# A change to a kernel

A Trainium2 kernel in raw Bass. Each change is traced through the code before it is run; then its result is given, and at the end why.

## The reference

~~~python
import numpy as np
import jax
import jax.numpy as jnp
def _softmax(x, axis=-1):
    return jax.nn.softmax(x, axis=axis)
def _gelu(x):
    return jax.nn.gelu(x, approximate=True)
def _silu(x):
    return jax.nn.silu(x)
def _sigmoid(x):
    return jax.nn.sigmoid(x)
def _layernorm(x, axis=-1, eps=1e-05):
    m = jnp.mean(x, axis=axis, keepdims=True)
    v = jnp.var(x, axis=axis, keepdims=True)
    return (x - m) / jnp.sqrt(v + eps)
def _scatter_add(tgt, idx, src, axis=0):
    return tgt.at[idx].add(src)
def _segment_sum(src, seg, n):
    return jax.ops.segment_sum(src, seg, n)
kernel_name = 'mk_flamingo_gated_d1_seqx_r2_9d30e7'
def setup_inputs(seed: int=0):
    np.random.seed(seed)
    _w = jnp.asarray
    def _rec_inputs():
        import jax
        import jax.numpy as jnp
        _rk = jax.random.key(seed)
        x = 0.5 + 0.2887 * jax.random.normal(jax.random.fold_in(_rk, 1), (4, 1024, 1024), jnp.float32)
        _lenS = 1024 - jax.random.randint(jax.random.fold_in(_rk, 7), (4,), 0, max(1, 1024 // 4) + 1, jnp.int32)
        _lenS2 = 1024 - jax.random.randint(jax.random.fold_in(_rk, 8), (4,), 0, max(1, 1024 // 4) + 1, jnp.int32)
        _ctx_512P = jax.random.normal(jax.random.fold_in(_rk, 11), (4, 16, 256), jnp.float32)
        _ctx_512c = jax.random.dirichlet(jax.random.fold_in(_rk, 511), 0.3 * jnp.ones((16,), jnp.float32), (4, 1024))
        _ctx_512t = jnp.einsum('bsk,bkd->bsd', _ctx_512c, _ctx_512P)
        _ctx_512t = _ctx_512t * jax.lax.rsqrt(jnp.mean(jnp.square(_ctx_512t)) + 1e-12) * 0.953939
        ctx_512 = 7.22013e-05 + 1.00017 * (_ctx_512t + 0.3 * jax.random.normal(jax.random.fold_in(_rk, 611), (4, 1024, 256), jnp.float32))
        _g = jax.random.normal(jax.random.fold_in(_rk, 9001), (2, 1), jnp.float32)
        _g = jnp.sign(_g) * jnp.maximum(jnp.abs(_g), 1.0) + (_g == 0) * 1.0
        g_xattn = _g[0]
        g_ffn = _g[1]
        return (x, ctx_512, g_xattn, g_ffn)
    x, ctx_512, g_xattn, g_ffn = _rec_inputs()
    def _L0_xattn_setup():
        import jax, jax.numpy as jnp
        import numpy as np
        P_ASEM = 0.6
        key = jax.random.key(seed)
        k1, k2, k3 = jax.random.split(key, 3)
        B, N, D = (8, 1024, 256)
        x = jax.random.normal(k1, (B, N, D), dtype=jnp.float32)
        adj = jax.random.uniform(k2, (B, N, N), dtype=jnp.float32)
        bound = 1.0 / np.sqrt(2 * D)
        W = jax.random.uniform(k3, (1, 2 * D), dtype=jnp.float32, minval=-bound, maxval=bound)
        b = jnp.zeros((1,), dtype=jnp.float32)
        return {'x': x, 'adj': adj, 'W': W, 'b': b}
    _L0_xattn_all = _L0_xattn_setup()
    _L0_xattn_in = {k: v for k, v in _L0_xattn_all.items() if k in ('W', 'b')}
    del _L0_xattn_all
    def _L0_ffn_setup():
        import jax, jax.numpy as jnp
        import numpy as np
        B, S, H, E = (4, 1024, 1024, 8)
        key = jax.random.key(seed)
        k_x, k_wg, k_w, k_b = jax.random.split(key, 4)
        x = jax.random.normal(k_x, (B, S, H), dtype=jnp.float32)
        wg = jax.random.normal(k_wg, (H, E), dtype=jnp.float32) * (1.0 / np.sqrt(H))
        W = jax.random.normal(k_w, (E, H, H), dtype=jnp.float32) * (1.0 / np.sqrt(H))
        b = jax.random.normal(k_b, (E, H), dtype=jnp.float32) * 0.01
        return {'x': x, 'wg': wg, 'W': W, 'b': b}
    _L0_ffn_all = _L0_ffn_setup()
    _L0_ffn_in = {k: v for k, v in _L0_ffn_all.items() if k in ('wg', 'W', 'b')}
    del _L0_ffn_all
    return {'x': x, 'ctx_512': ctx_512, 'g_xattn': g_xattn, 'g_ffn': g_ffn, 'L0_xattn_W': _L0_xattn_in['W'], 'L0_xattn_b': _L0_xattn_in['b'], 'L0_ffn_wg': _L0_ffn_in['wg'], 'L0_ffn_W': _L0_ffn_in['W'], 'L0_ffn_b': _L0_ffn_in['b']}
def reference(x, ctx_512, g_xattn, g_ffn, L0_xattn_W, L0_xattn_b, L0_ffn_wg, L0_ffn_W, L0_ffn_b):
    import jax
    import jax.numpy as jnp
    def _L0_xattn_ref(x, adj, W, b):
        import jax, jax.numpy as jnp
        import numpy as np
        P_ASEM = 0.6
        D = x.shape[-1]
        Wi = W[:, :D]
        Wj = W[:, D:]
        si = jnp.einsum('bnd,d->bn', x, Wi[0])
        sj = jnp.einsum('bnd,d->bn', x, Wj[0])
        xij = jax.nn.sigmoid(si[:, :, None] + sj[:, None, :] + b[0])
        return P_ASEM * xij + (1.0 - P_ASEM) * adj
    def _L0_ffn_ref(x, wg, W, b):
        import jax, jax.numpy as jnp
        import numpy as np
        B, S, H, E = (4, 1024, 1024, 8)
        Bv, Sv, Hv = x.shape
        Ev = W.shape[0]
        xt = x.reshape(-1, Hv)
        logits = xt @ wg
        probs = jax.nn.softmax(logits, axis=-1)
        idx = jnp.argmax(probs, axis=-1)
        gate = jnp.take_along_axis(probs, idx[:, None], axis=1)
        onehot = jax.nn.one_hot(idx, Ev, dtype=x.dtype)
        expert_out = jnp.einsum('nh,eoh->neo', xt, W) + b[None, :, :]
        combine = onehot * gate
        out = jnp.einsum('ne,neo->no', combine, expert_out)
        return out.reshape(Bv, Sv, Hv)
    x = x + jnp.tanh(g_xattn[0]) * _L0_xattn_ref(ctx_512, _layernorm(x, axis=-1), L0_xattn_W, L0_xattn_b)
    x = x + jnp.tanh(g_ffn[0]) * _L0_ffn_ref(_layernorm(x, axis=-1), L0_ffn_wg, L0_ffn_W, L0_ffn_b)
    return x
_drawn_inputs = setup_inputs
def setup_inputs(seed=0):
    import zlib
    import numpy as np
    out = dict(_drawn_inputs(seed))
    spreads = {}
    factors = {'L0_ffn_b': 8.0}
    for name, (base, spread) in spreads.items():
        noise = np.random.default_rng([zlib.crc32(name.encode()), seed]).standard_normal(out[name].shape)
        drawn = base * np.exp(spread * noise) if base else spread * noise
        out[name] = jnp.asarray(drawn.astype(out[name].dtype))
    for name, factor in factors.items():
        out[name] = (out[name] * factor).astype(out[name].dtype)
    return out
~~~

## The kernel

This version passes the check below. Parts that the changes do not touch are left out, as marked.

~~~python
from contextlib import ExitStack
import numpy as np
import concourse.bass as bass
from concourse import mybir
P = 128
F32 = mybir.dt.float32
F32R = mybir.dt.float32r
BF16 = mybir.dt.bfloat16
U32 = mybir.dt.uint32
I32 = mybir.dt.int32
ALU = mybir.AluOpType
ACT = mybir.ActivationFunctionType
AX = mybir.AxisListType
MIX = 0.6
EPS = 1e-5
def build(nc, x, ctx, g_xattn, g_ffn, mix_w, mix_b, wg, W, bias, out):
    B, S, H = x.shape
    D = ctx.shape[2]
    E = W.shape[0]
    N = B * S
    T = N // P
    K = H // P
    DC = D // P
    TB = S // P
    RING = 4
    assert (K, TB, DC) == (8, 8, 2) and T % RING == 0
    SLOTS = (N + E * (P - 1)) // P + 1
    assert SLOTS % RING == 0
    TAB = SLOTS + RING
    HALF = 512
    KH = K // 2
    G = 2 * K
    WP = 4
    NOBODY = 2 * N
    META = 4
    CG = 4
    NCG = T // CG
# ... lines 38 to 40 left out
    x1_rows = nc.dram_tensor("x1_rows", [N, H], F32, kind="Internal").ap()
    x1_t = x1_rows.rearrange("(b p c) h -> b c p h", b=B, c=TB)
    tok_rows = nc.dram_tensor("tok_rows", [N, META], F32, kind="Internal").ap()
    def tile_of(rows, t):
        return rows[bass.ds(t // TB, 1), bass.ds(t % TB, 1)].rearrange("b c p h -> (b c p) h")
    def group_of(rows, g):
        return rows[bass.ds(g // 2, 1), bass.ds(g % 2, 1)].rearrange("b a p h -> (b a p) h")
    w_blocks = W.rearrange("e (j p) h -> e j p h", p=P)
    st = ExitStack()
    with st:
        def sb(name, shape, dt=F32, where=st):
            return where.enter_context(nc.sbuf_tensor(name, shape, dt))
        def sem(name):
            return st.enter_context(nc.semaphore(name))
# ... lines 55 to 66 left out
            ctx_in = sb("ctx_in", [P, 2, CG * D], F32, zone1)
            ctx_tr = sb("ctx_tr", [P, CG, DC, P], F32, zone1)
            x1_tr = sb("x1_tr", [P, 2, K, P], F32, zone1)
# ... lines 70 to 77 left out
        with zone2:
# ... lines 79 to 81 left out
                x1 = sb("x1", [P, RING, H], F32, tiles_zone)
# ... lines 83 to 89 left out
            def sa(name, shape, dt=F32):
                return sb(name, shape, dt, zone2)
            ones = sa("ones", [P, P])
            ones_bf = sa("ones_bf", [P, P], BF16)
            rank_f = sa("rank_f", [P, P])
            rank_w = sa("rank_w", [P, P], BF16)
            wcol = sa("wcol", [P, 2 * DC])
            wj_bc = sa("wj_bc", [P, DC, P])
            gates = sa("gates", [P, 3])
            th = sa("th", [P, 2])
            c_sig = sa("c_sig", [P, 1])
            c_ln = sa("c_ln", [P, 1])
            half_b = sa("half_b", [P, 1])
            minus_half = sa("minus_half", [P, T])
            wg_sb = sa("wg_sb", [P, K, E])
            wg_mean = sa("wg_mean", [P, E])
            wg_c = sa("wg_c", [P, K, E])
            ln_raw = sa("ln_raw", [P, RING, 2, 6])
            ln_mv = sa("ln_mv", [P, RING, 2])
            ln_rs = sa("ln_rs", [P, RING, 4])
            ln_b = sa("ln_b", [P, RING])
            x1_raw = sa("x1_raw", [P, RING, 2, 6])
            si = sa("si", [P, T])
            lgt = sa("lgt", [E, 2, RING, P])
            mv_ring = sa("mv_ring", [P, RING, 2])
            x1_mv = sa("x1_mv", [P, T, 2])
            iota_lane = sa("iota_lane", [P, P])
            iota_slot = sa("iota_slot", [P, TAB])
            iota_full = sa("iota_full", [P, T])
# ... lines 119 to 145 left out
        bank = [st.enter_context(nc.psum_tensor(f"bank{i}", [P, HALF], F32)) for i in range(8)]
        out_ps = bank[0:2]
        xt_ps = bank[2:4]
        w_ps = bank[4:8]
        ctx_ps, sj_ps, lgt_ps, si_ps, mean_ps, lg_ps = bank[0:2], bank[4], bank[5], bank[6], bank[5], bank[7]
        rank_ps, total_ps = bank[0][:, 0:E * T], bank[0][:, E * T:2 * E * T]
        row_ps = bank[1]
        x_landed = [sem(f"x_landed{r}") for r in range(RING)]
        ctx_landed = [sem(f"ctx_landed{r}") for r in range(2)]
# ... lines 155 to 160 left out
        wcol_landed = sem("wcol_landed")
        wg_landed = sem("wg_landed")
# ... lines 163 to 169 left out
        tanh_ready = sem("tanh_ready")
        scales_ready = sem("scales_ready")
        wj_ready = sem("wj_ready")
        mean_ready = sem("mean_ready")
        wgc_ready = sem("wgc_ready")
        ctx_turned = sem("ctx_turned")
        ctx_copied = sem("ctx_copied")
        sj_summed = sem("sj_summed")
        sj_ready = sem("sj_ready")
        sig_ready = sem("sig_ready")
        raw_ready = sem("raw_ready")
        mv_ready = sem("mv_ready")
        lin_ready = sem("lin_ready")
        x1_ready = sem("x1_ready")
        raw1_ready = sem("raw1_ready")
        mv1_ready = sem("mv1_ready")
        mv_kept = sem("mv_kept")
        x1_turned = sem("x1_turned")
        x1_copied = sem("x1_copied")
        lgt_summed = sem("lgt_summed")
        lgt_copied = sem("lgt_copied")
        logits_ready = sem("logits_ready")
        iotas_ready = sem("iotas_ready")
        onehot_ready = sem("onehot_ready")
        less_max = sem("less_max")
        rstd_ready = sem("rstd_ready")
        scaled_ready = sem("scaled_ready")
        exp_ready = sem("exp_ready")
        gate_ready = sem("gate_ready")
# ... lines 199 to 216 left out
        LAST = T // RING - 1
        CTX_LOOPS = NCG - 2
        Q = T // 4
        W0_FIRST, W0_SECOND = 2, 4
        @block.sync
        def _(sp):
            for g in range(2):
                sp.dma_start(ctx_in[:, g, :], group_of(ctx_t, g)).then_inc(ctx_landed[g], 16)
            sp.dma_start(gates[:, 0:1], g_xattn.unsqueeze(0).to_broadcast([P, 1])).then_inc(gates_landed, 16)
            sp.dma_start(gates[:, 1:2], g_ffn.unsqueeze(0).to_broadcast([P, 1])).then_inc(gates_landed, 16)
            sp.dma_start(gates[:, 2:3], mix_b.unsqueeze(0).to_broadcast([P, 1])).then_inc(gates_landed, 16)
            with nc.allow_non_contiguous_dma(reason="512 weights, once, as columns"):
                sp.dma_start(wcol[:, :], mix_w.rearrange("a (c p) -> p (a c)", p=P)).then_inc(wcol_landed, 16)
            for r in range(RING):
                sp.dma_start(x_in[:, r, :], tile_of(x_t, r)).then_inc(x_landed[r], 16)
            sp.dma_start(wg_sb[:, :, :], wg.rearrange("(k p) e -> p k e", p=P)).then_inc(wg_landed, 16)
            sp.wait_ge(ctx_turned, 1)
            sp.dma_start(ctx_in[:, 0, :], group_of(ctx_t, 2)).then_inc(ctx_landed[0], 16)
            def tiles(i, ctx_par=None, more_x=True):
                for r in range(RING):
                    t = RING * i + r
                    sp.wait_ge(x1_ready, t + 1)
                    if more_x:
                        sp.dma_start(x_in[:, r, :], tile_of(x_t, t + RING)).then_inc(x_landed[r], 16)
                    sp.dma_start(tile_of(x1_t, t), x1[:, r, :]).then_inc(x1_stored[r], 16)
                    if r == 0 and ctx_par is not None:
                        sp.wait_ge(ctx_turned, i + 2)
                        sp.dma_start(ctx_in[:, ctx_par, :], group_of(ctx_t, i + 3)).then_inc(ctx_landed[ctx_par], 16)
                    if isinstance(i, int) and i >= LAST - 1:
                        j = RING * (i - LAST + 1) + r
                        sp.dma_start(w_raw[:, j, :], w_blocks[0, j]).then_inc(w_landed[j], 16)
            with sp.Fori(0, (NCG - 4) // 2) as ii:
                tiles(2 * ii, 1)
                tiles(2 * ii + 1, 0)
            tiles(NCG - 4, 1)
            for i in range(NCG - 3, LAST):
                tiles(i)
            tiles(LAST, more_x=False)
            sp.dma_start(bias_bc[:, 0, :], bias[0:1, :].to_broadcast([P, H])).then_inc(bias_landed, 16)
            sp.wait_ge(gate_ready, 1)
            sp.dma_start(tok_rows.rearrange("(b p c) m -> p b (c m)", b=B, c=TB),
                         tok[:, :, :].rearrange("p (b c) m -> p b (c m)", c=TB)).then_inc(tok_stored, 16)
            def load_weights(e):
                for j in range(K):
                    sp.wait_ge(w_turned, G * (e - 1) + 2 * j + 2)
                    sp.dma_start(w_raw[:, j, :], w_blocks[e, j]).then_inc(w_landed[j], 16)
            def load_bias(e):
                sp.wait_ge(w_lo_ready, G * e + 1)
                sp.dma_start(bias_bc[:, bass.ds(e % 2, 1), :].rearrange("p a h -> p (a h)"),
                             bias[bass.ds(e, 1), :].to_broadcast([P, H])).then_inc(bias_landed, 16)
            load_weights(1)
            with sp.Fori(1, E - 1) as e:
                load_bias(e)
                load_weights(e + 1)
            load_bias(E - 1)
        @block.gpsimd
        def _(pool):
            steps = [0]
            def link(ins):
                steps[0] += 1
                ins.then_inc(pool_step, 1)
                pool.wait_ge(pool_step, steps[0])
            nc.gpsimd.memset(minus_half[:, :], -0.5)
            link(nc.gpsimd.memset(ident[:, :], 0.0))
            link(nc.gpsimd.memset(ones[:, :], 1.0))
            link(nc.gpsimd.affine_select(out=ident[:, :], in_=ident[:, :], compare_op=ALU.not_equal, fill=1.0,
                                         base=0, pattern=[[-1, P]], channel_multiplier=1))
            nc.gpsimd.tensor_copy(ones_bf[:, :], ones[:, :])
            nc.gpsimd.memset(tok[:, :, :], 0.0)
            link(nc.gpsimd.affine_select(out=rank_f[:, :], in_=ones[:, :], compare_op=ALU.is_gt, fill=0.0,
                                         base=0, pattern=[[1, P]], channel_multiplier=-1))
            nc.gpsimd.tensor_scalar(rank_w[:, :], rank_f[:, :], -1.0, None, ALU.add).then_inc(masks_ready, 1)
            pool.wait_ge(scales_ready, 1)
            def settled(done, value):
                pool.wait_ge(done, value)
                pool.sem_inc(pool_passed, 1)
            def linear(t, r):
                first = steps[0] + 5 * t
                settled(mv_ready, t + 1)
                nc.gpsimd.tensor_scalar(ln_rs[:, r, 0:1], ln_mv[:, r, 1:2], EPS, None, ALU.add).then_inc(pool_step, 1)
                settled(pool_step, first + 1)
                nc.gpsimd.tensor_tensor(ln_rs[:, r, 1:2], ln_rs[:, r, 0:1], minus_half[:, 0:1],
                                        ALU.pow).then_inc(pool_step, 1)
                settled(pool_step, first + 2)
                nc.gpsimd.tensor_scalar(ln_rs[:, r, 2:3], ln_rs[:, r, 1:2], c_ln[:, 0:1], None,
                                        ALU.mult).then_inc(pool_step, 1)
                settled(pool_step, first + 3)
                nc.gpsimd.tensor_scalar(ln_rs[:, r, 3:4], ln_rs[:, r, 2:3], 1.0, None, ALU.add).then_inc(pool_step, 1)
                nc.gpsimd.tensor_scalar(ln_b[:, r:r + 1], ln_mv[:, r, 0:1], ln_rs[:, r, 2:3], -1.0,
                                        ALU.mult, ALU.mult).then_inc(pool_step, 1)
                settled(pool_step, first + 5)
                nc.gpsimd.tensor_scalar(x_in[:, r, :], x_in[:, r, :], ln_rs[:, r, 3:4], ln_b[:, r:r + 1],
                                        ALU.mult, ALU.add).then_inc(lin_ready, 1)
# ... lines 310 to 316 left out
                           allow_small_or_imprecise_dtypes=True)
            nc.gpsimd.iota(row[:, :].rearrange("p (b c) -> p b c", c=TB), [[S, B], [1, TB]], base=-NOBODY,
                           channel_multiplier=TB, allow_small_or_imprecise_dtypes=True).then_inc(iotas_ready, 1)
            with pool.Fori(0, T // RING) as i:
                for r in range(RING):
                    linear(RING * i + r, r)
            steps[0] += 5 * T
            pool.wait_ge(mv_kept, T // RING)
            link(nc.gpsimd.tensor_scalar(rstd[:, :], x1_mv[:, :, 1], EPS, None, ALU.add))
            link(nc.gpsimd.tensor_tensor(rstd[:, :], rstd[:, :], minus_half[:, :], ALU.pow))
            nc.gpsimd.tensor_copy(tok[:, :, 1], rstd[:, :])
            link(nc.gpsimd.tensor_tensor(tok[:, :, 2], x1_mv[:, :, 0], rstd[:, :], ALU.mult))
            nc.gpsimd.tensor_scalar(tok[:, :, 2], tok[:, :, 2], -1.0, None, ALU.mult).then_inc(rstd_ready, 1)
            pool.wait_ge(less_max, 1)
            nc.gpsimd.tensor_tensor(scaled[:, :, :], scaled[:, :, :], rstd[:, :].unsqueeze(1).to_broadcast([P, E, T]),
                                    ALU.mult).then_inc(scaled_ready, 1)
            pool.wait_ge(exp_ready, 1)
            nc.gpsimd.memset(meta_gat[:, :, :], 0.0)
            nc.gpsimd.memset(x_gat[:, :, :], 0.0)
# ... lines 336 to 358 left out
            AHEAD = RING - 1
# ... lines 360 to 375 left out
            for p in range(2):
                pool.wait_ge(row_stored[p], 16 * ((filled + 1 - p) // 2))
        @block.scalar
        def _(act):
            act.wait_ge(gates_landed, 48)
            nc.scalar.activation(th[:, :], gates[:, 0:2], ACT.Tanh).then_inc(tanh_ready, 1)
            def ctx_copy(g):
                act.wait_ge(ctx_turned, g + 1)
                for b in range(2):
                    last = nc.scalar.activation(
                        ctx_tr[:, 2 * b:2 * b + 2, :, :].rearrange("p c d n -> p (c d n)"), ctx_ps[b][:, :], ACT.Copy)
                last.then_inc(ctx_copied, 1)
            def sj_copy(g):
                act.wait_ge(sj_summed, g + 1)
                nc.scalar.activation(
                    sj[:, bass.ds((g // 2) % 2, 1), :, bass.ds(CG * (g % 2), CG)].rearrange("p a n c -> p c (a n)"),
                    sj_ps[:, :].rearrange("p (c n) -> p c n", c=CG), ACT.Identity, bias=half_b[:, 0:1])
                nc.scalar.activation(si[:, bass.ds(CG * g, CG)], si_ps[:, 0:CG], ACT.Identity,
                                     bias=half_b[:, 0:1]).then_inc(sj_ready, 1)
            def sigmoid(t, r):
                act.wait_ge(sj_ready, 2 * (t // TB) + 2)
                nc.scalar.activation(
                    sig[:, r % 2, :], sj[:, bass.ds((t // TB) % 2, 1), :, :].rearrange("p a n c -> p (a n c)"),
                    ACT.Sigmoid, bias=si[:, bass.ds(t, 1)]).then_inc(sig_ready, 1)
            act.wait_ge(scales_ready, 1)
            for g in range(2):
                ctx_copy(g)
                sj_copy(g)
            sigmoid(0, 0)
            def lgt_copy(i):
                act.wait_ge(lgt_summed, RING * i + RING)
                nc.scalar.activation(lgt[:, bass.ds(i % 2, 1), :, :].rearrange("e a t n -> e (a t n)"),
                                     lgt_ps[0:E, :], ACT.Copy).then_inc(lgt_copied, 1)
            def tiles(i, more_ctx, first=False, last=False):
                for r in range(RING):
                    t = RING * i + r
                    if more_ctx and r == 3:
                        sj_copy(i + 2)
                    if not (last and r == RING - 1):
                        act.wait_ge(x1_ready, t)
                        sigmoid(t + 1, (r + 1) % RING)
                    if r == 0 and not first:
                        lgt_copy(i - 1)
                    if more_ctx and r == 1:
                        ctx_copy(i + 2)
                    for g in range(2):
                        act.wait_ge(x1_turned, 2 * t + g + 1)
                        nc.scalar.activation(x1_tr[:, r % 2, KH * g:KH * (g + 1), :].rearrange("p k n -> p (k n)"),
                                             xt_ps[g][:, :], ACT.Copy).then_inc(x1_copied, 1)
            tiles(0, True, first=True)
            with act.Fori(1, CTX_LOOPS) as i:
# ... lines 427 to 484 left out
        def _(dve):
            steps = [0]
            def link(ins):
                steps[0] += 1
                ins.then_inc(dve_step, 1)
                dve.wait_ge(dve_step, steps[0])
            dve.wait_ge(tanh_ready, 1)
            nc.vector.tensor_scalar(c_sig[:, :], th[:, 0:1], MIX, None, ALU.mult)
            nc.vector.tensor_scalar(c_ln[:, :], th[:, 0:1], 1.0 - MIX, None, ALU.mult)
            nc.vector.tensor_scalar(half_b[:, :], gates[:, 2:3], 0.5, None, ALU.mult).then_inc(scales_ready, 1)
            dve.wait_ge(wcol_landed, 16)
            for c in range(DC):
                last = nc.vector.tensor_copy(wj_bc[:, c, :], wcol[:, DC + c:DC + c + 1].to_broadcast([P, P]))
            last.then_inc(wj_ready, 1)
            dve.wait_ge(mean_ready, 1)
            link(nc.vector.tensor_reduce(wg_mean[:, :], mean_ps[:, 0:K * E].rearrange("p (k e) -> p e k", k=K),
                                         AX.X, ALU.add))
            link(nc.vector.tensor_scalar(wg_mean[:, :], wg_mean[:, :], 1.0 / H, None, ALU.mult))
            nc.vector.tensor_tensor(wg_c[:, :, :], wg_sb[:, :, :],
                                    wg_mean[:, :].unsqueeze(1).to_broadcast([P, K, E]),
                                    ALU.subtract).then_inc(wgc_ready, 1)
            def settled(done, value):
                dve.wait_ge(done, value)
                dve.sem_inc(dve_passed, 1)
            def stats(t, r):
                dve.wait_ge(x_landed[r], 16 * ((t - r) // RING + 1))
                nc.vector.bn_stats(ln_raw[:, r, 0, :], x_in[:, r, 0:HALF])
                nc.vector.bn_stats(ln_raw[:, r, 1, :], x_in[:, r, HALF:H]).then_inc(raw_ready, 1)
            def moments(t, r):
                settled(raw_ready, t + 1)
                nc.vector.bn_aggr(ln_mv[:, r, :], ln_raw[:, r, :, :].rearrange("p a b -> p (a b)")).then_inc(mv_ready, 1)
            def tiles(i, last=False):
                for r in range(RING):
                    t = RING * i + r
                    ahead = not (last and r >= RING - 2)
                    dve.wait_ge(sig_ready, t + 1)
                    dve.wait_ge(lin_ready, t + 1)
                    dve.wait_ge(x1_stored[r], 16 * ((t - r) // RING))
                    nc.vector.scalar_tensor_tensor(out=x1[:, r, :], in0=sig[:, r % 2, :], scalar=c_sig[:, 0:1],
                                                   in1=x_in[:, r, :], op0=ALU.mult, op1=ALU.add).then_inc(x1_ready, 1)
                    if ahead:
                        stats(t + 2, (r + 2) % RING)
                    dve.wait_ge(x1_ready, t + 1)
                    nc.vector.bn_stats(x1_raw[:, r, 0, :], x1[:, r, 0:HALF])
                    nc.vector.bn_stats(x1_raw[:, r, 1, :], x1[:, r, HALF:H]).then_inc(raw1_ready, 1)
                    if ahead:
                        moments(t + 2, (r + 2) % RING)
                    settled(raw1_ready, t + 1)
                    nc.vector.bn_aggr(mv_ring[:, r, :],
                                      x1_raw[:, r, :, :].rearrange("p a b -> p (a b)")).then_inc(mv1_ready, 1)
                dve.wait_ge(mv1_ready, RING * i + RING)
                nc.vector.tensor_copy(x1_mv[:, bass.ds(RING * i, RING), :], mv_ring[:, :, :]).then_inc(mv_kept, 1)
            for t in range(2):
                stats(t, t)
                moments(t, t)
            with dve.Fori(0, LAST) as i:
                tiles(i)
            tiles(LAST, last=True)
            def cut_low(e, g, par):
                dve.wait_ge(w_hi_ready, G * e + g + 1)
                j, kh = g // 2, g % 2
                where = wt[:, bass.ds(par, 1), :, KH * kh:KH * (kh + 1), P * j:P * (j + 1)]
                nc.vector.tensor_tensor(where[:, :, 1].rearrange("p a k o -> p (a k) o"),
                                        w_ps[g % WP][:, :].rearrange("p (k o) -> p k o", k=KH),
                                        where[:, :, 0].rearrange("p a k o -> p (a k) o").bitcast(F32),
                                        ALU.subtract).then_inc(w_lo_ready, 1)
# ... lines 551 to 554 left out
            def after(step):
                dve.wait_ge(dve_step, step)
            def by_token(ap):
                return ap.rearrange("p e t -> p t e")
# ... lines 559 to 596 left out
            link(nc.vector.tensor_scalar(slot[:, :], pos[:, :], 7, None, ALU.arith_shift_right))
            nc.vector.tensor_scalar(lane[:, :], pos[:, :], P - 1, None, ALU.bitwise_and).then_inc(slots_ready, 1)
            dve.wait_ge(exp_ready, 1)
            link(nc.vector.reduce_sum(esum[:, :], by_token(scaled[:, :, :]), AX.X))
            link(nc.vector.reciprocal(esum[:, :], esum[:, :]))
            dve.wait_ge(rstd_ready, 1)
            nc.vector.tensor_scalar(tok[:, :, 0], esum[:, :], th[:, 1:2], None, ALU.mult).then_inc(gate_ready, 1)
            link(nc.vector.tensor_tensor(slot_hot[:, :, :], iota_slot[:, :].unsqueeze(1).to_broadcast([P, T, TAB]),
                                         slot[:, :].unsqueeze(2).to_broadcast([P, T, TAB]), ALU.is_equal))
# ... lines 606 to 682 left out
                        dve.nop()
        @block.tensor
        def _(pe):
            pe.wait_ge(masks_ready, 1)
            pe.wait_ge(wg_landed, 16)
            nc.tensor.matmul(mean_ps[:, 0:K * E], ones[:, :], wg_sb[:, :, :].rearrange("p k e -> p (k e)"),
                             start=True, stop=True).then_inc(mean_ready, 1)
            pe.wait_ge(wj_ready, 1)
            def turn_context(g, par):
                pe.wait_ge(ctx_landed[par], 16 * ((g - par) // 2 + 1))
                for c in range(CG):
                    for d in range(DC):
                        last = nc.tensor.transpose(ctx_ps[c // 2][:, P * (2 * (c % 2) + d):P * (2 * (c % 2) + d + 1)],
                                                   ctx_in[:, par, D * c + P * d:D * c + P * (d + 1)], ident[:, :])
                last.then_inc(ctx_turned, 1)
            def sum_sj(g):
                pe.wait_ge(ctx_copied, g + 1)
                for d in range(DC):
                    nc.tensor.matmul(sj_ps[:, :].rearrange("p (c n) -> p c n", c=CG), wj_bc[:, d, :],
                                     ctx_tr[:, :, d, :], start=(d == 0), stop=(d == DC - 1))
            def sum_si(g):
                for c in range(CG):
                    for d in range(DC):
                        last = nc.tensor.matmul(si_ps[:, c:c + 1], ctx_tr[:, c, d, :], wcol[:, d:d + 1],
                                                start=(d == 0), stop=(d == DC - 1))
                last.then_inc(sj_summed, 1)
            for g in range(2):
                turn_context(g, g)
                pe.wait_ge(sj_ready, g)
                sum_sj(g)
                sum_si(g)
            pe.wait_ge(wgc_ready, 1)
            def router_by_token(i, par):
                pe.wait_ge(lgt_copied, i + 1)
                for r in range(RING):
                    last = nc.tensor.matmul(
                        lg_ps[:, 0:E * T].rearrange("p (e t) -> p e t", e=E)[:, :, bass.ds(RING * i + r, 1)]
                        .rearrange("p e a -> p (e a)"),
                        lgt[:, par, r, :], ident[0:E, 0:E], start=True, stop=True)
                last.then_inc(logits_ready, 1)
            def tiles(i, par, more_ctx=True, first=False):
                for r in range(RING):
                    t = RING * i + r
                    pe.wait_ge(x1_ready, t + 1)
                    for g in range(2):
                        for k in range(KH):
                            last = nc.tensor.transpose(xt_ps[g][:, P * k:P * (k + 1)],
                                                       x1[:, r, P * (KH * g + k):P * (KH * g + k + 1)], ident[:, :])
                        last.then_inc(x1_turned, 1)
                    if more_ctx:
                        if r == 0:
                            turn_context(i + 2, par)
                        if r == 1:
                            pe.wait_ge(sj_ready, i + 2)
                            sum_sj(i + 2)
                        if r == 2:
                            sum_si(i + 2)
                    if r == 3 and not first:
                        router_by_token(i - 1, 1 - par)
                    if r == 0 and not first:
                        pe.wait_ge(lgt_copied, i)
                    pe.wait_ge(x1_copied, 2 * t + 2)
                    for k in range(K):
                        last = nc.tensor.matmul(lgt_ps[0:E, P * r:P * (r + 1)], wg_c[:, k, :], x1_tr[:, r % 2, k, :],
                                                start=(k == 0), stop=(k == K - 1))
                    last.then_inc(lgt_summed, 1)
            tiles(0, 0, first=True)
            tiles(1, 1)
            with pe.Fori(1, CTX_LOOPS // 2) as ii:
                tiles(2 * ii, 0)
                tiles(2 * ii + 1, 1)
            for i in range(CTX_LOOPS, LAST + 1):
                tiles(i, i % 2, more_ctx=False)
            router_by_token(LAST, LAST % 2)
            def weight_group(e, g):
                j, kh = g // 2, g % 2
                if kh == 0:
                    pe.wait_ge(w_landed[j], 16 * e + 16)
                for k in range(KH):
                    c = KH * kh + k
                    last = nc.tensor.transpose(w_ps[g % WP][:, P * k:P * (k + 1)], w_raw[:, j, P * c:P * (c + 1)],
                                               ident[:, :])
                last.then_inc(w_turned, 1)
# ... lines 766 to 830 left out
def kernel(**inputs):
# ... lines 832 to 836 left out
    for name in names:
        a = np.ascontiguousarray(inputs[name])
        arrays[f"in_{name}"] = a
        args.append(nc.dram_tensor(f"in_{name}", a.shape, mybir.dt.from_np(a.dtype), kind="ExternalInput").ap())
    shape = inputs["x"].shape
    args.append(nc.dram_tensor("out_x", shape, F32, kind="ExternalOutput").ap())
# ... lines 843 to 846 left out
~~~

## The check

Each version is built for the chip and then run in the instruction-level simulator with its race detector on. The run must end, and the outputs must be finite and agree with the reference within bounds. A version can fail by a data race, a semaphore race, a deadlock, NaN or inf, wrong values, a read of memory that it has not written, or a refusal by the build. The simulator fills memory that was never written with NaN and refuses most reads of bytes that still belong to an earlier tile.

## Change 1, to the kernel above

~~~diff
--- before.py
+++ after.py
@@ -93,13 +93,16 @@
             ones_bf = sa("ones_bf", [P, P], BF16)
             rank_f = sa("rank_f", [P, P])
             rank_w = sa("rank_w", [P, P], BF16)
-            wcol = sa("wcol", [P, 2 * DC])
+            wcol = sa("wcol", [P, DC])
+            wi_bc = sa("wi_bc", [P, D])
             wj_bc = sa("wj_bc", [P, DC, P])
             gates = sa("gates", [P, 3])
             th = sa("th", [P, 2])
             c_sig = sa("c_sig", [P, 1])
             c_ln = sa("c_ln", [P, 1])
-            half_b = sa("half_b", [P, 1])
+            c_mean = sa("c_mean", [P, 1])
+            unused = sa("unused", [P, 2, H], BF16)
+            eps_sum = sa("eps_sum", [P, RING])
             minus_half = sa("minus_half", [P, T])
             wg_sb = sa("wg_sb", [P, K, E])
             wg_mean = sa("wg_mean", [P, E])
@@ -108,11 +111,11 @@
             ln_mv = sa("ln_mv", [P, RING, 2])
             ln_rs = sa("ln_rs", [P, RING, 4])
             ln_b = sa("ln_b", [P, RING])
-            x1_raw = sa("x1_raw", [P, RING, 2, 6])
+            sig_sum = sa("sig_sum", [P, T])
+            x1_neg = sa("x1_neg", [P, T])
+            x1_sq = sa("x1_sq", [P, T])
             si = sa("si", [P, T])
             lgt = sa("lgt", [E, 2, RING, P])
-            mv_ring = sa("mv_ring", [P, RING, 2])
-            x1_mv = sa("x1_mv", [P, T, 2])
             iota_lane = sa("iota_lane", [P, P])
             iota_slot = sa("iota_slot", [P, TAB])
             iota_full = sa("iota_full", [P, T])
@@ -147,7 +150,7 @@
         out_ps = bank[0:2]
         xt_ps = bank[2:4]
         w_ps = bank[4:8]
-        ctx_ps, sj_ps, lgt_ps, si_ps, mean_ps, lg_ps = bank[0:2], bank[4], bank[5], bank[6], bank[5], bank[7]
+        ctx_ps, sj_ps, lgt_ps, mean_ps, lg_ps = bank[0:2], bank[4], bank[5], bank[6], bank[7]
         rank_ps, total_ps = bank[0][:, 0:E * T], bank[0][:, E * T:2 * E * T]
         row_ps = bank[1]
         x_landed = [sem(f"x_landed{r}") for r in range(RING)]
@@ -170,6 +173,8 @@
         tanh_ready = sem("tanh_ready")
         scales_ready = sem("scales_ready")
         wj_ready = sem("wj_ready")
+        wi_landed = sem("wi_landed")
+        ones_ready = sem("ones_ready")
         mean_ready = sem("mean_ready")
         wgc_ready = sem("wgc_ready")
         ctx_turned = sem("ctx_turned")
@@ -181,9 +186,9 @@
         mv_ready = sem("mv_ready")
         lin_ready = sem("lin_ready")
         x1_ready = sem("x1_ready")
-        raw1_ready = sem("raw1_ready")
-        mv1_ready = sem("mv1_ready")
-        mv_kept = sem("mv_kept")
+        neg_ready = sem("neg_ready")
+        sq_ready = sem("sq_ready")
+        si_ready = sem("si_ready")
         x1_turned = sem("x1_turned")
         x1_copied = sem("x1_copied")
         lgt_summed = sem("lgt_summed")
@@ -192,6 +197,7 @@
         iotas_ready = sem("iotas_ready")
         onehot_ready = sem("onehot_ready")
         less_max = sem("less_max")
+        var_ready = sem("var_ready")
         rstd_ready = sem("rstd_ready")
         scaled_ready = sem("scaled_ready")
         exp_ready = sem("exp_ready")
@@ -226,11 +232,14 @@
             sp.dma_start(gates[:, 1:2], g_ffn.unsqueeze(0).to_broadcast([P, 1])).then_inc(gates_landed, 16)
             sp.dma_start(gates[:, 2:3], mix_b.unsqueeze(0).to_broadcast([P, 1])).then_inc(gates_landed, 16)
             with nc.allow_non_contiguous_dma(reason="512 weights, once, as columns"):
-                sp.dma_start(wcol[:, :], mix_w.rearrange("a (c p) -> p (a c)", p=P)).then_inc(wcol_landed, 16)
+                sp.dma_start(wcol[:, :], mix_w[:, D:2 * D].rearrange("a (c p) -> p (a c)", p=P)).then_inc(wcol_landed, 16)
+            sp.dma_start(wi_bc[:, :], mix_w[:, 0:D].to_broadcast([P, D])).then_inc(wi_landed, 16)
             for r in range(RING):
                 sp.dma_start(x_in[:, r, :], tile_of(x_t, r)).then_inc(x_landed[r], 16)
-            sp.dma_start(wg_sb[:, :, :], wg.rearrange("(k p) e -> p k e", p=P)).then_inc(wg_landed, 16)
+                if r == 0:
+                    sp.dma_start(wg_sb[:, :, :], wg.rearrange("(k p) e -> p k e", p=P)).then_inc(wg_landed, 16)
             sp.wait_ge(ctx_turned, 1)
+            sp.wait_ge(si_ready, CG)
             sp.dma_start(ctx_in[:, 0, :], group_of(ctx_t, 2)).then_inc(ctx_landed[0], 16)
             def tiles(i, ctx_par=None, more_x=True):
                 for r in range(RING):
@@ -277,8 +286,10 @@
                 ins.then_inc(pool_step, 1)
                 pool.wait_ge(pool_step, steps[0])
             nc.gpsimd.memset(minus_half[:, :], -0.5)
+            nc.gpsimd.memset(eps_sum[:, :], H * EPS)
             link(nc.gpsimd.memset(ident[:, :], 0.0))
             link(nc.gpsimd.memset(ones[:, :], 1.0))
+            pool.sem_inc(ones_ready, 1)
             link(nc.gpsimd.affine_select(out=ident[:, :], in_=ident[:, :], compare_op=ALU.not_equal, fill=1.0,
                                          base=0, pattern=[[-1, P]], channel_multiplier=1))
             nc.gpsimd.tensor_copy(ones_bf[:, :], ones[:, :])
@@ -317,16 +328,25 @@
                            allow_small_or_imprecise_dtypes=True)
             nc.gpsimd.iota(row[:, :].rearrange("p (b c) -> p b c", c=TB), [[S, B], [1, TB]], base=-NOBODY,
                            channel_multiplier=TB, allow_small_or_imprecise_dtypes=True).then_inc(iotas_ready, 1)
-            with pool.Fori(0, T // RING) as i:
+            def x1_std(i):
+                four = bass.ds(RING * i, RING)
+                settled(sq_ready, RING * i + RING)
+                nc.gpsimd.tensor_tensor(rstd[:, four], x1_sq[:, four], eps_sum[:, :], ALU.add).then_inc(var_ready, 1)
+                settled(var_ready, i + 1)
+                nc.gpsimd.tensor_tensor(rstd[:, four], rstd[:, four], minus_half[:, 0:RING], ALU.pow).then_inc(
+                    rstd_ready, 1)
+            for r in range(RING):
+                linear(r, r)
+            with pool.Fori(1, T // RING) as i:
                 for r in range(RING):
                     linear(RING * i + r, r)
+                x1_std(i - 1)
+            x1_std(LAST)
             steps[0] += 5 * T
-            pool.wait_ge(mv_kept, T // RING)
-            link(nc.gpsimd.tensor_scalar(rstd[:, :], x1_mv[:, :, 1], EPS, None, ALU.add))
-            link(nc.gpsimd.tensor_tensor(rstd[:, :], rstd[:, :], minus_half[:, :], ALU.pow))
+            pool.wait_ge(rstd_ready, T // RING)
+            link(nc.gpsimd.tensor_scalar(rstd[:, :], rstd[:, :], float(np.sqrt(H)), None, ALU.mult))
             nc.gpsimd.tensor_copy(tok[:, :, 1], rstd[:, :])
-            link(nc.gpsimd.tensor_tensor(tok[:, :, 2], x1_mv[:, :, 0], rstd[:, :], ALU.mult))
-            nc.gpsimd.tensor_scalar(tok[:, :, 2], tok[:, :, 2], -1.0, None, ALU.mult).then_inc(rstd_ready, 1)
+            nc.gpsimd.tensor_tensor(tok[:, :, 2], x1_neg[:, :], rstd[:, :], ALU.mult)
             pool.wait_ge(less_max, 1)
             nc.gpsimd.tensor_tensor(scaled[:, :, :], scaled[:, :, :], rstd[:, :].unsqueeze(1).to_broadcast([P, E, T]),
                                     ALU.mult).then_inc(scaled_ready, 1)
@@ -379,6 +399,7 @@
         def _(act):
             act.wait_ge(gates_landed, 48)
             nc.scalar.activation(th[:, :], gates[:, 0:2], ACT.Tanh).then_inc(tanh_ready, 1)
+            nc.scalar.activation(unused[:, 1, 0:2], gates[:, 0:2], ACT.Sigmoid)
             def ctx_copy(g):
                 act.wait_ge(ctx_turned, g + 1)
                 for b in range(2):
@@ -389,14 +410,13 @@
                 act.wait_ge(sj_summed, g + 1)
                 nc.scalar.activation(
                     sj[:, bass.ds((g // 2) % 2, 1), :, bass.ds(CG * (g % 2), CG)].rearrange("p a n c -> p c (a n)"),
-                    sj_ps[:, :].rearrange("p (c n) -> p c n", c=CG), ACT.Identity, bias=half_b[:, 0:1])
-                nc.scalar.activation(si[:, bass.ds(CG * g, CG)], si_ps[:, 0:CG], ACT.Identity,
-                                     bias=half_b[:, 0:1]).then_inc(sj_ready, 1)
+                    sj_ps[:, :].rearrange("p (c n) -> p c n", c=CG), ACT.Identity, bias=gates[:, 2:3]).then_inc(sj_ready, 1)
             def sigmoid(t, r):
                 act.wait_ge(sj_ready, 2 * (t // TB) + 2)
+                act.wait_ge(si_ready, t + 1)
                 nc.scalar.activation(
                     sig[:, r % 2, :], sj[:, bass.ds((t // TB) % 2, 1), :, :].rearrange("p a n c -> p (a n c)"),
-                    ACT.Sigmoid, bias=si[:, bass.ds(t, 1)]).then_inc(sig_ready, 1)
+                    ACT.Sigmoid, bias=si[:, bass.ds(t, 1)], accum_out=sig_sum[:, bass.ds(t, 1)]).then_inc(sig_ready, 1)
             act.wait_ge(scales_ready, 1)
             for g in range(2):
                 ctx_copy(g)
@@ -414,10 +434,15 @@
                     if not (last and r == RING - 1):
                         act.wait_ge(x1_ready, t)
                         sigmoid(t + 1, (r + 1) % RING)
-                    if r == 0 and not first:
+                    if r == 1 and not first:
                         lgt_copy(i - 1)
                     if more_ctx and r == 1:
                         ctx_copy(i + 2)
+                    act.wait_ge(neg_ready, t + 1)
+                    if not (first and r == 0):
+                        act.wait_ge(sq_ready, t)
+                    nc.scalar.activation(unused[:, 1, :], x1[:, r, :], ACT.Square, bias=x1_neg[:, bass.ds(t, 1)],
+                                         accum_out=x1_sq[:, bass.ds(t, 1)]).then_inc(sq_ready, 1)
                     for g in range(2):
                         act.wait_ge(x1_turned, 2 * t + g + 1)
                         nc.scalar.activation(x1_tr[:, r % 2, KH * g:KH * (g + 1), :].rearrange("p k n -> p (k n)"),
@@ -491,11 +516,24 @@
             dve.wait_ge(tanh_ready, 1)
             nc.vector.tensor_scalar(c_sig[:, :], th[:, 0:1], MIX, None, ALU.mult)
             nc.vector.tensor_scalar(c_ln[:, :], th[:, 0:1], 1.0 - MIX, None, ALU.mult)
-            nc.vector.tensor_scalar(half_b[:, :], gates[:, 2:3], 0.5, None, ALU.mult).then_inc(scales_ready, 1)
+            nc.vector.tensor_scalar(c_mean[:, :], th[:, 0:1], -MIX / H, None, ALU.mult).then_inc(scales_ready, 1)
             dve.wait_ge(wcol_landed, 16)
             for c in range(DC):
-                last = nc.vector.tensor_copy(wj_bc[:, c, :], wcol[:, DC + c:DC + c + 1].to_broadcast([P, P]))
+                last = nc.vector.tensor_copy(wj_bc[:, c, :], wcol[:, c:c + 1].to_broadcast([P, P]))
             last.then_inc(wj_ready, 1)
+            def sum_si(g, c, par):
+                t = CG * g + c
+                if not (isinstance(t, int) and t == 0):
+                    dve.wait_ge(si_ready, t)
+                nc.vector.scalar_tensor_tensor(
+                    out=unused[:, 0, 0:D], in0=ctx_in[:, par, D * c:D * (c + 1)],
+                    scalar=1.0, in1=wi_bc[:, :], op0=ALU.mult, op1=ALU.mult,
+                    accum_out=si[:, bass.ds(t, 1)]).then_inc(si_ready, 1)
+            dve.wait_ge(wi_landed, 16)
+            for g in range(2):
+                dve.wait_ge(ctx_landed[g], 16)
+                for c in range(CG):
+                    sum_si(g, c, g)
             dve.wait_ge(mean_ready, 1)
             link(nc.vector.tensor_reduce(wg_mean[:, :], mean_ps[:, 0:K * E].rearrange("p (k e) -> p e k", k=K),
                                          AX.X, ALU.add))
@@ -513,7 +551,7 @@
             def moments(t, r):
                 settled(raw_ready, t + 1)
                 nc.vector.bn_aggr(ln_mv[:, r, :], ln_raw[:, r, :, :].rearrange("p a b -> p (a b)")).then_inc(mv_ready, 1)
-            def tiles(i, last=False):
+            def tiles(i, ctx_par=None, last=False):
                 for r in range(RING):
                     t = RING * i + r
                     ahead = not (last and r >= RING - 2)
@@ -522,22 +560,25 @@
                     dve.wait_ge(x1_stored[r], 16 * ((t - r) // RING))
                     nc.vector.scalar_tensor_tensor(out=x1[:, r, :], in0=sig[:, r % 2, :], scalar=c_sig[:, 0:1],
                                                    in1=x_in[:, r, :], op0=ALU.mult, op1=ALU.add).then_inc(x1_ready, 1)
+                    nc.vector.tensor_scalar(x1_neg[:, bass.ds(t, 1)], sig_sum[:, bass.ds(t, 1)], c_mean[:, 0:1],
+                                            ln_mv[:, r, 0:1], ALU.mult, ALU.subtract).then_inc(neg_ready, 1)
                     if ahead:
                         stats(t + 2, (r + 2) % RING)
-                    dve.wait_ge(x1_ready, t + 1)
-                    nc.vector.bn_stats(x1_raw[:, r, 0, :], x1[:, r, 0:HALF])
-                    nc.vector.bn_stats(x1_raw[:, r, 1, :], x1[:, r, HALF:H]).then_inc(raw1_ready, 1)
+                    if ctx_par is not None:
+                        if r == 0:
+                            dve.wait_ge(ctx_landed[ctx_par], 16 * ((i + 2 - ctx_par) // 2 + 1))
+                        sum_si(i + 2, r, ctx_par)
+                    elif ahead:
+                        dve.wait_ge(raw_ready, t + 3)
                     if ahead:
                         moments(t + 2, (r + 2) % RING)
-                    settled(raw1_ready, t + 1)
-                    nc.vector.bn_aggr(mv_ring[:, r, :],
-                                      x1_raw[:, r, :, :].rearrange("p a b -> p (a b)")).then_inc(mv1_ready, 1)
-                dve.wait_ge(mv1_ready, RING * i + RING)
-                nc.vector.tensor_copy(x1_mv[:, bass.ds(RING * i, RING), :], mv_ring[:, :, :]).then_inc(mv_kept, 1)
             for t in range(2):
                 stats(t, t)
                 moments(t, t)
-            with dve.Fori(0, LAST) as i:
+            with dve.Fori(0, CTX_LOOPS // 2) as ii:
+                tiles(2 * ii, 0)
+                tiles(2 * ii + 1, 1)
+            for i in range(CTX_LOOPS, LAST):
                 tiles(i)
             tiles(LAST, last=True)
             def cut_low(e, g, par):
@@ -683,35 +724,32 @@
                         dve.nop()
         @block.tensor
         def _(pe):
+            pe.wait_ge(ones_ready, 1)
+            for n in range(8):
+                nc.tensor.matmul(mean_ps[:, 0:P], ones[:, :], ones[:, :], start=True, stop=True)
             pe.wait_ge(masks_ready, 1)
-            pe.wait_ge(wg_landed, 16)
-            nc.tensor.matmul(mean_ps[:, 0:K * E], ones[:, :], wg_sb[:, :, :].rearrange("p k e -> p (k e)"),
-                             start=True, stop=True).then_inc(mean_ready, 1)
-            pe.wait_ge(wj_ready, 1)
-            def turn_context(g, par):
+            def turn_context(g, par, banks=ctx_ps):
                 pe.wait_ge(ctx_landed[par], 16 * ((g - par) // 2 + 1))
                 for c in range(CG):
                     for d in range(DC):
-                        last = nc.tensor.transpose(ctx_ps[c // 2][:, P * (2 * (c % 2) + d):P * (2 * (c % 2) + d + 1)],
+                        last = nc.tensor.transpose(banks[c // 2][:, P * (2 * (c % 2) + d):P * (2 * (c % 2) + d + 1)],
                                                    ctx_in[:, par, D * c + P * d:D * c + P * (d + 1)], ident[:, :])
                 last.then_inc(ctx_turned, 1)
             def sum_sj(g):
                 pe.wait_ge(ctx_copied, g + 1)
                 for d in range(DC):
-                    nc.tensor.matmul(sj_ps[:, :].rearrange("p (c n) -> p c n", c=CG), wj_bc[:, d, :],
-                                     ctx_tr[:, :, d, :], start=(d == 0), stop=(d == DC - 1))
-            def sum_si(g):
-                for c in range(CG):
-                    for d in range(DC):
-                        last = nc.tensor.matmul(si_ps[:, c:c + 1], ctx_tr[:, c, d, :], wcol[:, d:d + 1],
-                                                start=(d == 0), stop=(d == DC - 1))
+                    last = nc.tensor.matmul(sj_ps[:, :].rearrange("p (c n) -> p c n", c=CG), wj_bc[:, d, :],
+                                            ctx_tr[:, :, d, :], start=(d == 0), stop=(d == DC - 1))
                 last.then_inc(sj_summed, 1)
-            for g in range(2):
-                turn_context(g, g)
-                pe.wait_ge(sj_ready, g)
-                sum_sj(g)
-                sum_si(g)
-            pe.wait_ge(wgc_ready, 1)
+            turn_context(0, 0)
+            turn_context(1, 1, xt_ps)
+            pe.wait_ge(wj_ready, 1)
+            sum_sj(0)
+            pe.wait_ge(sj_ready, 1)
+            sum_sj(1)
+            pe.wait_ge(wg_landed, 16)
+            nc.tensor.matmul(mean_ps[:, 0:K * E], ones[:, :], wg_sb[:, :, :].rearrange("p k e -> p (k e)"),
+                             start=True, stop=True).then_inc(mean_ready, 1)
             def router_by_token(i, par):
                 pe.wait_ge(lgt_copied, i + 1)
                 for r in range(RING):
@@ -720,32 +758,36 @@
                         .rearrange("p e a -> p (e a)"),
                         lgt[:, par, r, :], ident[0:E, 0:E], start=True, stop=True)
                 last.then_inc(logits_ready, 1)
+            def logits(i, r, t):
+                pe.wait_ge(x1_copied, 2 * t + 2)
+                for k in range(K):
+                    last = nc.tensor.matmul(lgt_ps[0:E, P * r:P * (r + 1)], wg_c[:, k, :], x1_tr[:, r % 2, k, :],
+                                            start=(k == 0), stop=(k == K - 1))
+                last.then_inc(lgt_summed, 1)
             def tiles(i, par, more_ctx=True, first=False):
                 for r in range(RING):
                     t = RING * i + r
                     pe.wait_ge(x1_ready, t + 1)
+                    if not (first and r == 0):
+                        pe.wait_ge(x1_copied, 2 * t)
                     for g in range(2):
                         for k in range(KH):
                             last = nc.tensor.transpose(xt_ps[g][:, P * k:P * (k + 1)],
                                                        x1[:, r, P * (KH * g + k):P * (KH * g + k + 1)], ident[:, :])
                         last.then_inc(x1_turned, 1)
-                    if more_ctx:
-                        if r == 0:
-                            turn_context(i + 2, par)
-                        if r == 1:
-                            pe.wait_ge(sj_ready, i + 2)
-                            sum_sj(i + 2)
-                        if r == 2:
-                            sum_si(i + 2)
+                    if r == 1 and not first:
+                        pe.wait_ge(lgt_copied, i)
+                    if first and r == 0:
+                        pe.wait_ge(wgc_ready, 1)
+                    else:
+                        logits(i if r else i - 1, (r - 1) % RING, t - 1)
+                    if more_ctx and r == 0:
+                        turn_context(i + 2, par)
+                    if more_ctx and r == 2:
+                        pe.wait_ge(sj_ready, i + 2)
+                        sum_sj(i + 2)
                     if r == 3 and not first:
                         router_by_token(i - 1, 1 - par)
-                    if r == 0 and not first:
-                        pe.wait_ge(lgt_copied, i)
-                    pe.wait_ge(x1_copied, 2 * t + 2)
-                    for k in range(K):
-                        last = nc.tensor.matmul(lgt_ps[0:E, P * r:P * (r + 1)], wg_c[:, k, :], x1_tr[:, r % 2, k, :],
-                                                start=(k == 0), stop=(k == K - 1))
-                    last.then_inc(lgt_summed, 1)
             tiles(0, 0, first=True)
             tiles(1, 1)
             with pe.Fori(1, CTX_LOOPS // 2) as ii:
@@ -753,6 +795,7 @@
                 tiles(2 * ii + 1, 1)
             for i in range(CTX_LOOPS, LAST + 1):
                 tiles(i, i % 2, more_ctx=False)
+            logits(LAST, RING - 1, T - 1)
             router_by_token(LAST, LAST % 2)
             def weight_group(e, g):
                 j, kh = g // 2, g % 2
~~~

### Trace

1. The diff, hunk by hunk.
 - Buffers: `wcol` shrinks to [P, DC]. New are `wi_bc` [P, D], `c_mean`, `unused` [P,2,H] bf16, `eps_sum`, `sig_sum`, `x1_neg`, `x1_sq`. `half_b`, `x1_raw`, `mv_ring`, `x1_mv` go.
 - PSUM: `si_ps` goes, and `mean_ps` moves from bank 5 to bank 6.
 - Semaphores: `wi_landed`, `ones_ready`, `neg_ready`, `sq_ready`, `si_ready`, `var_ready` are new; `raw1_ready`, `mv1_ready`, `mv_kept` go.
 - SP: half of mix_w goes to `wcol`, the other half is broadcast to `wi_bc`; wg is loaded earlier; `si_ready` >= 4 is awaited before group 2.
 - Pool: memset of `eps_sum`, `sem_inc(ones_ready)`, `x1_std` per group, a new tail.
 - ACT: a dummy Sigmoid, sj bias `gates[:, 2:3]`, sigmoid with `accum_out`, `lgt_copy` at r == 1, a Square with accumulator.
 - DVE: `sum_si`, `x1_neg`, bn work for x1 removed, loop split in two parities.
 - PE: eight warm-up matmuls, group 1 turned into `xt_ps`, logits one tile late.

2. Algebra. Formerly si and sj each got b/2; now sj gets the whole b and si none, so the sum is unchanged. x1 = c_sig·sig + lin. The mean of lin is mean·(1+rs·c_ln) + ln_b, with ln_b = -mean·rs·c_ln, which is the mean of x. So -mean(x1) = sig_sum·(-MIX·th/H) - mean(x), which is `x1_neg`. Square sums (x1 - mean)². The rstd is (sq + H·EPS)^-0.5 · sqrt(H) = (var+EPS)^-0.5. `tok[..., 2]` = -mean·rstd, the former sign. Values agree.

3. Is `ctx_ps` for group 1 consistent with the copy? `turn_context(1, 1, xt_ps)` writes banks 2 and 3. The printed `ctx_copy(g)` reads `ctx_ps[b][:, :]`, banks 0 and 1, and the diff's ACT hunks change only `sj_copy`, whose context begins right after `last.then_inc(ctx_copied, 1)`. The ACT hunk displays `for b in range(2):` as context at the first hunk's end, and the next hunk starts at the following part. Between these two hunks lie exactly the lines `last = nc.scalar.activation(` and `ctx_tr[...], ctx_ps[b][:, :], ACT.Copy)`. Hunk one ends at new line 405 and hunk two begins at 410, so unchanged lines sit between them. The later call `for g in range(2): ctx_copy(g); sj_copy(g)` has no banks argument either. So for g = 1 ACT copies banks 0 and 1, which hold group 0's transposes.

4. What follows in time: after `ctx_turned` >= 2, ACT copies group 0's data again to `ctx_tr`. `sum_sj(1)` then computes sj columns c = 4..7 of batch 0 from group 0. Those columns of `xij` for batch 0 therefore equal columns of group 0: column n·8+c for c in 4..7 repeats c-4. They are finite. The error in sj is of the order of the weights times ctx, with W up to 1/sqrt(512) = 0.044 over 256 elements: sj has a spread near 0.4. Through the sigmoid (slope up to 0.25), 0.6 and tanh(g) >= 0.76 this moves half the columns of 1024 rows of x1 by about 0.06, against x of about 0.5. It also moves router logits and may flip experts for some tokens.

5. Could something else fail earlier? PE in `turn_context(1, ...)` writes banks 2 and 3 while ACT reads banks 0 and 1: no conflict. First x1 transposes into banks 2 and 3 follow in PE order, and nobody reads the earlier contents.

6. `turn_context(2, 0)` at tile 0 writes banks 0 and 1 again. Its guard is that the copies of groups 0 and 1 are done: `sum_sj(1)` waited `ctx_copied` >= 2. For i = 1, `turn_context(3, 1)` comes after `sum_sj(2)`, which waited `ctx_copied` >= 3. Closed.

7. `ctx_tr` overwritten by `ctx_copy(1)` while `sum_sj(0)` reads: ACT runs ctx_copy(0), sj_copy(0), which waits `sj_summed` >= 1, then ctx_copy(1). That order holds. In the loop, `ctx_copy(i+2)` at r = 1 follows `sj_copy(i+1)`, issued at r = 3 of the trip before.

8. `ctx_in` reuse. SP reloads parity 0 after `ctx_turned` >= 1 and `si_ready` >= 4. In `tiles`, at r = 0 of trip i, SP waits `x1_ready` >= 4i+1 and `ctx_turned` >= i+2, then loads group i+3 into the slot of group i+1. DVE reads group i+1 in `sum_si` during trip i-1; for i = 0, in the prologue. The x1 write of tile 4i is issued after those reads, and sigmoid(4i) needs only `si_ready` >= 4i+1. Does `x1_ready` 4i+1 imply their completion? Last read is si index 4(i+1)+3 = 4i+7, whereas consecutive `sum_si` calls wait `si_ready` >= t, so index 4i+6 is complete. The final one, 4i+7, precedes the x1 write of tile 4i by `moments` and waits, and the Trainium skill's Vector page says the next operation starts only once the pipe empties, but not as a visibility fence. For a WAR over its input, that suffices physically; x1 completion comes behind it in one in-order queue. Whether the detector counts it is unshown.

9. `unused[:, 1, 0:2]`: the dummy Sigmoid and the first Square both write on ACT, with no `sq_ready` wait at first r = 0, but the `neg_ready` wait lies between, and DVE raises `neg_ready` only behind its `sig_ready` wait. `unused[:, 0]` writes are chained by `si_ready`. `x1_neg` reads `sig_sum`, guarded by `sig_ready`, and `ln_mv[:, r, 0:1]`, guarded by `lin_ready`, whose chain waited `mv_ready`. The next `moments` writes other r slots.

10. Warm-up: `mean_ps` [:, 0:128] in bank 6, `ones` set before `link` ends, then `sem_inc`. The later mean matmul follows on PE in order with start=True.

11. Logits delay: tile t transposes wait `x1_copied` >= 2t; logits(t-1) wait `x1_copied` >= 2t. At r = 0 logits(i-1, 3) gives `lgt_summed` 4i; ACT's `lgt_copy(i-1)` at r = 1 waits 4i. PE at r = 1 waits `lgt_copied` >= i before logits(i, 0). ACT performs `lgt_copy` before that tile's Square and x1_copied waits, so no cycle. `x1_tr` slot r%2 for tile t+1 awaits `x1_turned` 2t+3; logits(t-1), which read the same slot, were issued before those transposes, and TensorE completes matmuls in program order.

12. Pool: `x1_std(i-1)` waits `sq_ready` >= 4i after linear of trip i, whose x_in loads need `x1_ready` and, where SP still loads context groups, `ctx_turned`. No cycle. `settled(rstd_ready)`-style counts reach 8 = T // RING. The DVE line `dve.wait_ge(rstd_ready, 1)` guards a write of `tok[:, :, 0]`; now it opens early. `tok` column 0 is distinct from 1 and 2. But SP stores `tok` after `gate_ready`, and the tail `tok[..., 1]` and `[..., 2]` writes are ordered only by `exp_ready`: scaled_ready follows them in the Pool queue, exp follows scaled, and esum awaits `exp_ready`. The writes precede, yet carry no increment of their own; each Q7 core does its own share in order.

13. Weighing. Step 3 is certain on every schedule: group 1's transposes go to banks 2 and 3 and the copy reads banks 0 and 1. One reservation: the two diff lines of `ctx_copy` between hunks are not reprinted, but a diff leaves out only unchanged lines. The possible ordering complaints of steps 8 and 12 rank below. The forecast is finite, wrong values.

Verdict before the run: it gives wrong values (chance of passing: 6 in 100).

### Result

The version gave wrong values.

~~~text
output 0 (4, 1024, 1024): relative error 4.823e-02 (under 2e-2 is asked for); farthest at (0, 817, 420): 1.037619948387146 for 3.0514349937438965
~~~

## Trying a fix

Step 3 found it. The farthest element (0, 817, 420) fits: batch 0, and 420 = 52·8 + 4, so c = 4, a column of group 1. `ctx_copy` must read group 1 from `xt_ps`, which keeps the change's separate banks. The relative error 4.823e-02 fits step 4's estimate.

~~~diff
--- before.py
+++ after.py
@@ -401,9 +401,9 @@
             nc.scalar.activation(th[:, :], gates[:, 0:2], ACT.Tanh).then_inc(tanh_ready, 1)
             nc.scalar.activation(unused[:, 1, 0:2], gates[:, 0:2], ACT.Sigmoid)
-            def ctx_copy(g):
+            def ctx_copy(g, banks=ctx_ps):
                 act.wait_ge(ctx_turned, g + 1)
                 for b in range(2):
                     last = nc.scalar.activation(
-                        ctx_tr[:, 2 * b:2 * b + 2, :, :].rearrange("p c d n -> p (c d n)"), ctx_ps[b][:, :], ACT.Copy)
+                        ctx_tr[:, 2 * b:2 * b + 2, :, :].rearrange("p c d n -> p (c d n)"), banks[b][:, :], ACT.Copy)
                 last.then_inc(ctx_copied, 1)
             def sj_copy(g):
@@ -420,5 +420,5 @@
             act.wait_ge(scales_ready, 1)
             for g in range(2):
-                ctx_copy(g)
+                ctx_copy(g, xt_ps if g else ctx_ps)
                 sj_copy(g)
             sigmoid(0, 0)
~~~

Group 1 is now copied from the banks that hold it, and later groups keep `ctx_ps`. The new reads of banks 2 and 3 follow `ctx_turned` >= 2. The first x1 transposes into them come after `sum_sj(1)`, which waits for `ctx_copied` >= 2. No count or allocation changes. A second numeric fault in the new statistics could still be hidden, but the algebra of step 2 holds, so a pass is likely. Chance of passing: 90 in 100.

The patched version passed the check.

The patch cures the fault and gives up nothing of the change. The run confirms it in the simulator; it was not run on a chip. "The relative error 4.823e-02 fits step 4's estimate" is unsupported: step 4 estimates shifts in x1, not a relative error of the output. `dve.wait_ge(rstd_ready, 1)` is met after the first group, but the writes of `tok[:, :, 1]` and `tok[:, :, 2]` are ordered through `scaled_ready` and `exp_ready`; an increment on the write of `tok[:, :, 2]`, awaited there, would only be more direct.

## Why change 1 failed

The rule comes from the code: the engine that writes a group's transposes and the engine that copies them out must name the same banks. In the first kernel both groups used `ctx_ps`, and the `ctx_copied` wait in `sum_sj(0)` held back PE's second turn until group 0 was copied. A chip would read the same wrong banks, by the code (not run).

The trace in hindsight. The forecast was right, and by the real cause: step 3 decided it.

Step 3 says between the hunks lie "exactly the lines" of the copy. Four lines lie there: those two, `last.then_inc(ctx_copied, 1)` and `def sj_copy(g):`. So the next hunk's context does not begin "right after" the increment. Its claim that the ACT hunks "change only `sj_copy`" is false too: they also change `sigmoid`, move `lgt_copy`, and add the dummy Sigmoid and the Square, as step 1 lists. None of them touches `ctx_copy`, so the conclusion stands.

Step 8 says "the next operation starts only once the pipe empties". The Trainium skill's VectorE page adds that a next op that is not held starts earlier, so that sentence alone does not settle the last `sum_si` read on a chip. The patched version keeps that code, and the simulator accepted it.

Step 11 speaks of `x1_copied` waits on ACT. ACT waits there for `x1_turned` and increments `x1_copied`; the place that step 11 gives `lgt_copy` holds.

Step 12 noted that `rstd_ready` opens early, and step 13 ranked this as a possible ordering complaint. The patched version keeps that wait too, and the check raised no complaint. Step 12's "exp follows scaled" rests on left-out ACT lines; step 3 does not.

To carry over. When a change sends some of a producer's writes to another buffer, here other PSUM banks, check that every engine that reads that data is given the same buffer. A completion semaphore shows that a write is done, not where it landed.
